# A change to a kernel

A Trainium2 kernel in raw Bass. Each change is traced through the code before it is run; then its result is given, and at the end why.

## The inputs

The reference program's inputs, by name, type and shape:

~~~text
L0_attn_x: float32 [8, 1024, 128]
L0_attn_W_in: float32 [512, 128]
L0_attn_W_conv: float32 [256, 1, 4]
L0_attn_b_conv: float32 [256]
L0_attn_W_xproj: float32 [40, 256]
L0_attn_W_dt: float32 [256, 8]
L0_attn_b_dt: float32 [256]
L0_attn_A_log: float32 [256, 16]
L0_attn_D: float32 [256]
L0_attn_W_out: float32 [128, 256]
L0_ffn_w_gate: int32 [384, 128]
L0_ffn_w_up: int32 [384, 128]
L0_ffn_w_down: int32 [128, 384]
~~~

## The kernel

This version passes the check below. Parts that the changes do not touch are left out, as marked.

~~~python
import concourse.bass as bass
from concourse import mybir
from contextlib import ExitStack
def mamba_block_and_gated_ffn(
    nc: bass.Bass,
    x_in: bass.AP,
    W_in: bass.AP,
    W_conv: bass.AP,
    b_conv: bass.AP,
    W_xproj: bass.AP,
    W_dt: bass.AP,
    b_dt: bass.AP,
    A_log: bass.AP,
    D_skip: bass.AP,
    W_out: bass.AP,
    w_gate: bass.AP,
    w_up: bass.AP,
    w_down: bass.AP,
    out: bass.AP,
):
    fp32 = mybir.dt.float32
    bf16 = mybir.dt.bfloat16
    int32 = mybir.dt.int32
    ALU = mybir.AluOpType
    ACT = mybir.ActivationFunctionType
    BATCH, SEQ, DIM = x_in.shape
    DI = W_dt.shape[0]
    R = W_dt.shape[1]
    NS = A_log.shape[1]
    HID = w_gate.shape[0]
    TAPS = W_conv.shape[2]
    SCALE = 1.0 / 127.0
    EPS = 1e-5
    LN_SHIFT = 2.0 ** -22
    P = 128
    T = 512
    TT = T // P
    CPB = SEQ // T
    CHUNKS = BATCH * CPB
    DT = DI // P
    HT = HID // P
    GD = P // NS
    CB = 4
    QPT = P // 32 * 4 // CB
    QUADS = DT * QPT
    GROUPS = QUADS * CB
    PARTS = 3
    HALO = TAPS - 1
    RING = 4
    assert CPB == 2 and DIM == P and GD == 8 and QUADS == 8
    x_v = x_in.rearrange("b (c a p) d -> (b c) p a d", c=CPB, p=P)
    out_v = out.rearrange("b (c a p) d -> (b c) p a d", c=CPB, p=P)
    ctx = ExitStack()
    with ctx:
        def sb(name, shape, dt=fp32):
            return ctx.enter_context(nc.sbuf_tensor(name, shape, dt))
        def sem(name):
            return ctx.enter_context(nc.semaphore(name))
        CONV, RES, BW, CW, OW, GW, UW, DW = 0, 8, 10, 12, 14, 16, 19, 22
        NW = 25
        dbu = sb("dbu", [P, RING, CB, T])
        dbu_flat = dbu[:, :, :, :].rearrange("p r c t -> p (r c t)")
        w_rows = dbu_flat[:, 0:NW * P].rearrange("p (w m) -> p w m", m=P)
        w_int = dbu_flat[:, NW * P:(2 * NW - GW) * P].bitcast(int32).rearrange("p (w m) -> p w m", m=P)
        w_in_rows = sb("w_in_rows", [P, DT, P])
        conv_w = sb("conv_w", [P, DT, TAPS])
        alog_rows = sb("alog_rows", [GROUPS, P])
        wx_dt = sb("wx_dt", [R, DI])
        wdt_T = sb("wdt_T", [R, DI])
        bconv = sb("bconv", [P, DT])
        bdt = sb("bdt", [P, DT])
        dskip = sb("dskip", [P, DT])
        wT = sb("wT", [P, NW, P])
        w_delta = sb("w_delta", [P, DT, DI])
        a_exp = sb("a_exp", [P, GROUPS])
        a_neg = sb("a_neg", [P, GROUPS])
        ident = sb("ident", [P, P])
        sel = sb("sel", [P, QPT, PARTS, 32])
        rep = sb("rep", [PARTS * 32, QPT, P], bf16)
        eps_col = sb("eps_col", [P, 1])
        one_col = sb("one_col", [P, 1])
        zero_col = sb("zero_col", [P, 1])
        x_t = sb("x_t", [P, 2, TT, P])
        x_again = sb("x_again", [P, 2, TT, P])
        stats_seen = sb("stats_seen", [P, 1])
        stats1 = sb("stats1", [P, TT, 6])
        mv1 = sb("mv1", [P, TT, 2])
        lnv1 = sb("lnv1", [P, TT])
        rstd1 = sb("rstd1", [P, TT])
# ... lines 90 to 96 left out
        e_dt = sb("e_dt", [P, DT, T])
        s_dt = sb("s_dt", [P, DT, T])
# ... lines 99 to 117 left out
        banks = [ctx.enter_context(nc.psum_tensor(f"bank{i}", [P, T], fp32)) for i in range(8)]
        dA = banks[0:4]
        c_bank, y_bank, w0, w1 = banks[4:8]
        weights_in = sem("weights_in")
        consts_set = sem("consts_set")
        sel_step = sem("sel_step")
        w_scaled = sem("w_scaled")
        wT_made = sem("wT_made")
        wT_kept = sem("wT_kept")
        wdelta_made = sem("wdelta_made")
        a_done = sem("a_done")
        setup_done = sem("setup_done")
        x_loaded = [sem(f"x_loaded{i}") for i in range(2)]
# ... lines 131 to 137 left out
        xT_kept = sem("xT_kept")
# ... lines 139 to 144 left out
        dexp_done = sem("dexp_done")
        dabs_done = sem("dabs_done")
        dkept = sem("dkept")
        dfactor_done = sem("dfactor_done")
# ... lines 149 to 152 left out
        delta_done = sem("delta_done")
# ... lines 154 to 188 left out
        LOADS = 15
        def over_chunks(eng, chunk):
            def batch(b, first, last):
                for c in range(CPB):
                    chunk(b * CPB + c, c, not (last and c == CPB - 1), not last,
                          not (first and c == 0), not first)
            batch(0, True, False)
            with eng.Fori(1, BATCH - 1) as b:
                batch(b, False, False)
            batch(BATCH - 1, False, True)
        def stack_count(k, par):
            return 8 * PARTS * CB * (k - par + 2)
        def x_count(k, par):
            return 8 * (k - par + 2)
        @block.sync
        def _(sp):
            sp.dma_start(w_in_rows[:, :, :], W_in[0:DI, :].rearrange("(t p) m -> p t m", p=P)).then_inc(weights_in, 16)
            sp.dma_start(w_rows[:, RES:RES + DT, :], W_in[DI:2 * DI, :].rearrange("(t p) m -> p t m", p=P)).then_inc(weights_in, 16)
            sp.dma_start(conv_w[:, :, :], W_conv.rearrange("(t p) o k -> p t (o k)", p=P)).then_inc(weights_in, 16)
            sp.dma_start(alog_rows[:, :], A_log.rearrange("(g l) n -> g (l n)", g=GROUPS)).then_inc(weights_in, 16)
            sp.dma_start(wx_dt[:, :], W_xproj[0:R, :]).then_inc(weights_in, 16)
            sp.dma_start(wdt_T[:, :], W_dt.rearrange("d r -> r d"), allow_slow_non_contiguous=True).then_inc(weights_in, 16)
            for col, vec in ((bconv, b_conv), (bdt, b_dt), (dskip, D_skip)):
                sp.dma_start(col[:, :], vec.rearrange("(t p) -> p t", p=P), allow_slow_non_contiguous=True).then_inc(weights_in, 16)
            for at, row in ((BW, R), (CW, R + NS)):
                rows = W_xproj[row:row + NS, :].rearrange("n (t m) -> n t m", t=DT)
                sp.dma_start(w_rows[:, at:at + DT, :], rows.unsqueeze(0).broadcast_to([GD, NS, DT, P])).then_inc(weights_in, 16)
            sp.dma_start(w_rows[:, OW:OW + DT, :], W_out.rearrange("m (t p) -> m t p", p=P)).then_inc(weights_in, 16)
            sp.dma_start(w_int[:, 0:HT, :], w_gate.rearrange("(t p) m -> p t m", p=P)).then_inc(weights_in, 16)
            sp.dma_start(w_int[:, HT:2 * HT, :], w_up.rearrange("(t p) m -> p t m", p=P)).then_inc(weights_in, 16)
            sp.dma_start(w_int[:, 2 * HT:3 * HT, :], w_down.rearrange("m (t p) -> m t p", p=P)).then_inc(weights_in, 16)
            def load_x(k, par):
                sp.dma_start(x_t[:, par, :, :], x_v[k, :, :, :]).then_inc(x_loaded[par], 16)
            def reload_x(k, par):
                sp.dma_start(x_again[:, par, :, :], x_v[k, :, :, :]).then_inc(x_reloaded[par], 16)
            def spread_du(par, q):
                tile, sub, slot = q // QPT, q % QPT, q % RING
                for c in range(CB):
                    row = 32 * c + GD * sub
                    sp.dma_start(dbu[:, slot, c, :],
                                 du[row:row + GD, par, tile, :].unsqueeze(1).broadcast_to([GD, NS, T]))\
                      .then_inc(du_spread[slot], 16)
            def stack_delta(par, j):
                for c in range(CB):
                    sp.dma_start(stack[32 * j:32 * j + 32, par, c, :, :],
                                 part[j][32 * c:32 * c + 32, :, :]).then_inc(stacked[par], 16)
            def store(k, par):
                sp.wait_ge(fin_done, k + 1)
                sp.dma_start(out_v[k, :, :, :], fin[:, par, :, :]).then_inc(stored[par], 16)
            load_x(0, 0)
            load_x(1, 1)
            sp.wait_ge(du_done, 1)
            spread_du(0, 0)
            for j in range(PARTS):
                sp.wait_ge((part0_done, part1_done, part2_done)[j], 1)
                stack_delta(0, j)
            spread_du(0, 1)
            spread_du(0, 2)
            spread_du(0, 3)
            def chunk(k, par, has_next, has_after_next, has_previous, has_before_previous):
                nxt = 1 - par
                if has_after_next:
                    sp.wait_ge(norm1_done, k + 1)
                    load_x(k + 2, par)
                if has_previous and not (isinstance(k, int) and k == 1):
                    sp.wait_ge(x2_done, k - 1)
                reload_x(k, par)
                for s in range(RING, QUADS):
                    sp.wait_ge(scan_done, GROUPS * k + CB * (s - RING + 1))
                    spread_du(par, s)
                    if s == RING and has_before_previous:
                        store(k - 2, par)
                if has_next:
                    sp.wait_ge(weights_in, 16 * LOADS)
                    sp.wait_ge(du_done, k + 2)
                    sp.wait_ge(scan_done, GROUPS * k + CB * (RING + 1))
                    spread_du(nxt, 0)
                    sp.wait_ge(part0_done, k + 2)
                    stack_delta(nxt, 0)
                    sp.wait_ge(part1_done, k + 2)
                    stack_delta(nxt, 1)
                    sp.wait_ge(part2_done, k + 2)
                    stack_delta(nxt, 2)
                    for s in range(1, RING):
                        sp.wait_ge(scan_done, GROUPS * k + CB * (s + RING + 1))
                        spread_du(nxt, s)
            over_chunks(sp, chunk)
            store(CHUNKS - 2, 0)
            store(CHUNKS - 1, 1)
            for par in range(2):
                sp.wait_ge(stored[par], 16 * CHUNKS // 2)
        @block.gpsimd
        def _(pool):
            nc.gpsimd.memset(ident[:, :], 0.0).then_inc(sel_step, 1)
            nc.gpsimd.memset(sel[:, :, :, :], 1.0).then_inc(sel_step, 1)
            nc.gpsimd.memset(eps_col[:, :], EPS).then_inc(consts_set, 1)
            nc.gpsimd.memset(one_col[:, :], 1.0 + LN_SHIFT).then_inc(consts_set, 1)
            nc.gpsimd.memset(zero_col[:, :], 0.0).then_inc(consts_set, 1)
            nc.gpsimd.memset(xT[:, 0:HALO], 0.0).then_inc(consts_set, 1)
            pool.wait_ge(sel_step, 2)
            nc.gpsimd.affine_select(out=ident[:, :], in_=ident[:, :], compare_op=ALU.not_equal, fill=1.0,
                                    base=0, pattern=[[-1, P]], channel_multiplier=1).then_inc(consts_set, 1)
            nc.gpsimd.affine_select(out=sel[:, :, :, :], in_=sel[:, :, :, :], compare_op=ALU.is_ge, fill=0.0,
                                    base=0, pattern=[[P, QPT], [0, PARTS], [-NS, 32]], channel_multiplier=1)\
              .then_inc(sel_step, 1)
            pool.wait_ge(sel_step, 3)
            nc.gpsimd.affine_select(out=sel[:, :, :, :], in_=sel[:, :, :, :], compare_op=ALU.is_ge, fill=0.0,
                                    base=NS - 1, pattern=[[-P, QPT], [0, PARTS], [NS, 32]], channel_multiplier=-1)\
              .then_inc(consts_set, 1)
            def times_b(k, par, s, turn):
                slot = s % RING
                pool.wait_ge(du_spread[slot], 16 * CB * turn)
                if s == 0:
                    pool.wait_ge(b_kept, k + 1)
                nc.gpsimd.tensor_tensor(dbu[:, slot, :, :], dbu[:, slot, :, :],
                                        b_rep[:, par, :].unsqueeze(1).broadcast_to([P, CB, T]), ALU.mult)\
                  .then_inc(dbu_done, 1)
            def times_e(k):
                pool.wait_ge(dfactor_done, k + 1)
                nc.gpsimd.tensor_tensor(s_dt[:, :, :], s_dt[:, :, :], e_dt[:, :, :], ALU.mult).then_inc(dsquare_done, 1)
            def add_relu(k):
                pool.wait_ge(dlog_done, k + 1)
                if not (isinstance(k, int) and k < 1):
                    pool.wait_ge(part0_done, k)
                nc.gpsimd.tensor_tensor(delta[:, :, :], relu_dt[:, :, :], s_dt[:, :, :], ALU.add).then_inc(delta_done, 1)
            def times_u(k, par):
                pool.wait_ge(delta_done, k + 1)
                if not (isinstance(k, int) and k < 2):
                    pool.wait_ge(dbu_done, QUADS * (k - 1))
                nc.gpsimd.tensor_tensor(du[:, par, :, :], delta[:, :, :], u_res[:, par, 0:DT, :], ALU.mult)\
                  .then_inc(du_done, 1)
            def first_rest(k):
                pool.wait_ge(part0_done, k + 1)
                nc.gpsimd.tensor_tensor(rest[:, :, :], delta[:, :, :], part[0][:, :, :], ALU.subtract)\
                  .then_inc(rest_done, 1)
            def last_part(k, par):
                pool.wait_ge(part1_done, k + 1)
                if not (isinstance(k, int) and k < 1):
                    pool.wait_ge(stacked[1 - par], stack_count(k - 1, 1 - par))
                nc.gpsimd.tensor_tensor(part[2][:, :, :], rest[:, :, :], part[1][:, :, :], ALU.subtract)\
                  .then_inc(part2_done, 1)
# ... lines 330 to 335 left out
            times_b(0, 0, 1, 1)
            def chunk(k, par, has_next, has_after_next, has_previous, has_before_previous):
                for s in range(QUADS):
                    if has_next and s == 2:
                        times_e(k + 1)
                    if has_next and s == 3:
                        add_relu(k + 1)
                    if has_next and s == 4:
                        times_u(k + 1, 1 - par)
                        first_rest(k + 1)
                    if has_next and s == 5:
                        last_part(k + 1, 1 - par)
                    if s + 2 < QUADS:
                        times_b(k, par, s + 2, 2 * k + (s + 2) // RING + 1)
                    elif has_next:
                        times_b(k + 1, 1 - par, s + 2 - QUADS, 2 * k + 3)
            over_chunks(pool, chunk)
        @block.scalar
        def _(act):
            act.wait_ge(consts_set, 6)
            act.wait_ge(wT_kept, 7)
            nc.scalar.activation(a_exp[:, :], a_exp[:, :], ACT.Exp).then_inc(a_done, 1)
            def exps(k, s):
                tile, sub = s // QPT, s % QPT
                for c in range(CB):
                    g = tile * QPT * CB + QPT * c + sub
                    act.wait_ge(delta_spread, GROUPS * k + CB * s + c + 1)
                    nc.scalar.activation(dA[c][:, :], dA[c][:, :], ACT.Exp, scale=a_neg[:, g:g + 1]).then_inc(dA_done, 1)
            def rstd(k, mv_done, mv, lnv, lnv_done, r, r_done):
                act.wait_ge(mv_done, k + 1)
                nc.scalar.activation(lnv[:, :], mv[:, :, 1], ACT.Ln, bias=eps_col[:, 0:1]).then_inc(lnv_done, 1)
                act.wait_ge(lnv_done, k + 1)
                nc.scalar.activation(r[:, :], lnv[:, :], ACT.Exp, scale=-0.5).then_inc(r_done, 1)
            def keep_xT(k, par):
                act.wait_ge(xT_made, k + 1)
                nc.scalar.activation(xT[:, HALO + T * par:HALO + T * par + T], w0[:, :], ACT.Copy).then_inc(xT_kept, 1)
            def keep_pre(k, i):
                act.wait_ge(pre_made, 4 * k + i + 1)
                if i < DT:
                    nc.scalar.activation(pre[:, i, :], (w1, w0, w1, w1)[i][:, :], ACT.Identity,
                                         bias=bconv[:, i:i + 1]).then_inc(pre_kept, 1)
                else:
                    nc.scalar.activation(pre[:, i, :], (w1, w0, w1, w1)[i][:, :], ACT.Copy).then_inc(pre_kept, 1)
            def silu_u(k, par):
                act.wait_ge(pre_kept, 4 * k + 4)
                if not (isinstance(k, int) and k < 2):
                    act.wait_ge(y_done, DT * (k - 1))
                nc.scalar.activation(u_res[:, par, :, :], pre[:, :, :], ACT.Silu).then_inc(u_done, 1)
            def keep_b(k, par):
                act.wait_ge(b_made, k + 1)
                if not (isinstance(k, int) and k < 2):
                    act.wait_ge(dbu_done, QUADS * (k - 1))
                nc.scalar.activation(b_rep[:, par, :], w1[:, :], ACT.Copy).then_inc(b_kept, 1)
            def keep_draw(k, i):
                act.wait_ge(draw_made, DT * k + i + 1)
                nc.scalar.activation(a_dt[:, i, :], (w0, w1)[i][:, :], ACT.Abs, bias=bdt[:, i:i + 1]).then_inc(dabs_done, 1)
                nc.scalar.activation(relu_dt[:, i, :], (w0, w1)[i][:, :], ACT.Relu, bias=bdt[:, i:i + 1]).then_inc(dkept, 1)
            def exp_delta(k):
                act.wait_ge(dabs_done, DT * (k + 1))
                nc.scalar.activation(e_dt[:, :, :], a_dt[:, :, :], ACT.Exp, scale=-1.0).then_inc(dexp_done, 1)
            def ln_delta(k):
                nc.scalar.activation(a_dt[:, :, :], e_dt[:, :, :], ACT.Ln, bias=one_col[:, 0:1]).then_inc(dln_done, 1)
            def first_part(k, par):
                act.wait_ge(delta_done, k + 1)
                if not (isinstance(k, int) and k < 1):
                    act.wait_ge(stacked[1 - par], stack_count(k - 1, 1 - par))
                nc.scalar.activation(part[0][:, :, :], delta[:, :, :], ACT.Copy).then_inc(part0_done, 1)
            def second_part(k):
                act.wait_ge(rest_done, k + 1)
                nc.scalar.activation(part[1][:, :, :], rest[:, :, :], ACT.Copy).then_inc(part1_done, 1)
            def keep_x2T(k):
                act.wait_ge(x2T_made, k + 1)
                nc.scalar.activation(x2T[:, :], w1[:, :], ACT.Copy).then_inc(x2T_kept, 1)
            def keep_gate(k, i):
                act.wait_ge(gate_made, HT * k + i + 1)
                nc.scalar.activation(ffn_h[:, i, :], (w0, w1)[i % 2][:, :], ACT.Copy).then_inc(gate_kept, 1)
            def silu_gate(k):
                act.wait_ge(gate_kept, HT * (k + 1))
                nc.scalar.activation(ffn_h[:, :, :], ffn_h[:, :, :], ACT.Silu).then_inc(gate_done, 1)
            def norm1(k):
                rstd(k, mv1_done, mv1, lnv1, lnv1_done, rstd1, rstd1_done)
            def norm2(k):
                rstd(k, mv2_done, mv2, lnv2, lnv2_done, rstd2, rstd2_done)
            def exp_and_ln_table():
                nc.scalar.preload_act_table_set("natural_log_exp_and_others")
            exp_and_ln_table()
            act.wait_ge(setup_done, 1)
            norm1(0)
            keep_xT(0, 0)
            norm1(1)
            for i in range(4):
                keep_pre(0, i)
            silu_u(0, 0)
            exp_and_ln_table()
            keep_b(0, 0)
            keep_draw(0, 0)
            keep_draw(0, 1)
            exp_delta(0)
            act.wait_ge(dexp_done, 1)
            ln_delta(0)
            keep_xT(1, 1)
            first_part(0, 0)
            second_part(0)
            for i in range(4):
                keep_pre(1, i)
            exps(0, 0)
            def chunk(k, par, has_next, has_after_next, has_previous, has_before_previous):
                for s in range(QUADS):
                    if s == 1 and has_after_next:
                        norm1(k + 2)
                    if s == 2 and has_previous:
                        norm2(k - 1)
                    if s + 1 < QUADS:
                        exps(k, s + 1)
                    elif has_next:
                        exps(k + 1, 0)
                    if s == 0 and has_next:
                        silu_u(k + 1, 1 - par)
                        exp_and_ln_table()
                    if s == 1 and has_next:
                        keep_b(k + 1, 1 - par)
                        keep_draw(k + 1, 0)
                        keep_draw(k + 1, 1)
                        exp_delta(k + 1)
                        act.wait_ge(dexp_done, k + 2)
                        ln_delta(k + 1)
                    if s == 2 and has_after_next:
                        keep_xT(k + 2, par)
                    if s == 3 and has_previous:
                        keep_x2T(k - 1)
                        for i in range(HT):
                            keep_gate(k - 1, i)
                        silu_gate(k - 1)
                        exp_and_ln_table()
                    if s == 4:
                        if has_next:
                            first_part(k + 1, 1 - par)
                        if has_after_next:
                            keep_pre(k + 2, 0)
                    if s == 5:
                        if has_after_next:
                            keep_pre(k + 2, 1)
                        if has_next:
                            second_part(k + 1)
                        if has_after_next:
                            keep_pre(k + 2, 2)
                    if s == 7 and has_after_next:
                        keep_pre(k + 2, 3)
            over_chunks(act, chunk)
            norm2(CHUNKS - 1)
            keep_x2T(CHUNKS - 1)
            for i in range(HT):
                keep_gate(CHUNKS - 1, i)
            silu_gate(CHUNKS - 1)
        @block.vector
        def _(dve):
            dve.wait_ge(weights_in, 16 * LOADS)
            for i in range(DT):
                for tap in range(TAPS):
                    nc.vector.tensor_scalar(w_rows[:, CONV + TAPS * i + tap, :], w_in_rows[:, i, :],
                                            conv_w[:, i, tap:tap + 1], None, ALU.mult).then_inc(w_scaled, 1)
            nc.vector.tensor_scalar(w_rows[:, GW:NW, :], w_int[:, :, :], SCALE, None, ALU.mult).then_inc(w_scaled, 1)
            for i in range(6):
                dve.wait_ge(wT_made, i + 1)
                nc.vector.tensor_copy(wT[:, 4 * i:4 * i + 4, :].rearrange("p a b -> p (a b)"), banks[i][:, :])\
                  .then_inc(wT_kept, 1)
            dve.wait_ge(wT_made, 7)
            nc.vector.tensor_copy(wT[:, NW - 1, :], banks[6][:, 0:P])
            nc.vector.tensor_copy(a_exp[:, :], banks[6][:, P:P + GROUPS]).then_inc(wT_kept, 1)
            dve.wait_ge(wT_made, 8)
            nc.vector.tensor_copy(rep[:, :, :].rearrange("p a b -> p (a b)"), banks[7][0:PARTS * 32, :]).then_inc(wT_kept, 1)
            dve.wait_ge(wdelta_made, 1)
            nc.vector.tensor_copy(w_delta[:, :, :].rearrange("p a b -> p (a b)"), banks[0][:, :]).then_inc(wT_kept, 1)
            dve.wait_ge(a_done, 1)
            nc.vector.tensor_scalar(a_neg[:, :], a_exp[:, :], -1.0, None, ALU.mult).then_inc(setup_done, 1)
            def scans(k, par, s):
                slot = s % RING
                dve.wait_ge(dbu_done, QUADS * k + s + 1)
                if par and s == 0:
                    dve.wait_ge(carried, QUADS // 2 * (k - par) + QUADS)
                for c in range(CB):
                    start = carry[:, s, c:c + 1] if par else 0.0
                    dve.wait_ge(dA_done, GROUPS * k + CB * s + c + 1)
                    nc.vector.tensor_tensor_scan(h[:, s % 2, c, :], dA[c][:, :], dbu[:, slot, c, :], start,
                                                 ALU.mult, ALU.add).then_inc(scan_done, 1)
            def times_c(k, par, s):
                dve.wait_ge(scan_done, GROUPS * k + CB * (s + 1))
                if not par:
                    nc.vector.tensor_copy(carry[:, s, :], h[:, s % 2, :, T - 1]).then_inc(carried, 1)
                if s == 0:
                    dve.wait_ge(c_made, k + 1)
                if not (isinstance(k, int) and k == 0 and s < 2):
                    dve.wait_ge(sum_done, QUADS * k + s - 1)
                nc.vector.tensor_tensor(hc[:, s % 2, :, :], h[:, s % 2, :, :],
                                        c_bank[:, :].unsqueeze(1).broadcast_to([P, CB, T]), ALU.mult).then_inc(hc_done, 1)
            def gate_y(k, par, i):
                dve.wait_ge(sum_done, QUADS * k + QPT * (i + 1))
                nc.vector.scalar_tensor_tensor(out=y_skip[:, :], in0=u_res[:, par, i, :], scalar=dskip[:, i:i + 1],
                                               in1=y_bank[:, :], op0=ALU.mult, op1=ALU.add).then_inc(skip_done, 1)
                dve.wait_ge(skip_done, DT * k + i + 1)
                if not (isinstance(k, int) and k < 1):
                    dve.wait_ge(mix_made, k)
                nc.vector.tensor_tensor(y_gated[:, i, :], y_skip[:, :], u_res[:, par, DT + i, :], ALU.mult)\
                  .then_inc(y_done, 1)
            def layer_stats(k, x_of, stats, stats_done, mv, mv_done):
                for a in range(TT):
                    nc.vector.bn_stats(stats[:, a, :], x_of(a)).then_inc(stats_done, 1)
                dve.wait_ge(stats_done, TT * (k + 1))
                nc.vector.tensor_copy(stats_seen[:, :], stats[:, TT - 1, 0:1])
                for a in range(TT):
                    last = nc.vector.bn_aggr(mv[:, a, :], stats[:, a, :])
                last.then_inc(mv_done, 1)
            def layer_norm(k, x_of, mv, r, r_done, y, y_done_sem):
                dve.wait_ge(r_done, k + 1)
                for a in range(TT):
                    last = nc.vector.tensor_scalar(y[:, a, :], x_of(a), mv[:, a, 0:1], r[:, a:a + 1],
                                                   ALU.subtract, ALU.mult)
                last.then_inc(y_done_sem, 1)
            def stats_1(k, par):
                dve.wait_ge(x_loaded[par], x_count(k, par))
                if not (isinstance(k, int) and k < 1):
                    dve.wait_ge(norm1_done, k)
                layer_stats(k, lambda a: x_t[:, par, a, :], stats1, stats1_done, mv1, mv1_done)
            def norm_1(k, par):
                if not (isinstance(k, int) and k < 1):
                    dve.wait_ge(xT_made, k)
                layer_norm(k, lambda a: x_t[:, par, a, :], mv1, rstd1, rstd1_done, xn, norm1_done)
            def add_mix(k, par):
                dve.wait_ge(mix_made, k + 1)
                dve.wait_ge(x_reloaded[par], x_count(k, par))
                if not (isinstance(k, int) and k < 1):
                    dve.wait_ge(fin_done, k)
                nc.vector.tensor_tensor(x2[:, :, :], x_again[:, par, :, :],
                                        w0[:, :].rearrange("p (a b) -> p a b", a=TT), ALU.add).then_inc(x2_done, 1)
            def stats_2(k):
                dve.wait_ge(x2_done, k + 1)
                layer_stats(k, lambda a: x2[:, a, :], stats2, stats2_done, mv2, mv2_done)
            def norm_2(k):
                layer_norm(k, lambda a: x2[:, a, :], mv2, rstd2, rstd2_done, x2n, norm2_done)
            def series_factor(k):
                dve.wait_ge(dexp_done, k + 1)
                nc.vector.tensor_scalar(s_dt[:, :, :], e_dt[:, :, :], 1.0 / 3.0, -0.5, ALU.mult, ALU.add)\
                  .then_inc(dfactor_done, 1)
            def softplus(k):
                dve.wait_ge(dsquare_done, k + 1)
                nc.vector.scalar_tensor_tensor(out=s_dt[:, :, :], in0=s_dt[:, :, :], scalar=1.0, in1=e_dt[:, :, :],
                                               op0=ALU.add, op1=ALU.mult).then_inc(dseries_done, 1)
                dve.wait_ge(dseries_done, k + 1)
                dve.wait_ge(dln_done, k + 1)
                nc.vector.tensor_tensor(s_dt[:, :, :], s_dt[:, :, :], a_dt[:, :, :], ALU.min).then_inc(dlog_done, 1)
            def times_up(k, i):
                dve.wait_ge(up_made, HT * k + i + 1)
                if i == 0:
                    dve.wait_ge(gate_done, k + 1)
                nc.vector.tensor_tensor(ffn_h[:, i, :], ffn_h[:, i, :], (w0, w1)[i % 2][:, :], ALU.mult)\
                  .then_inc(ffn_h_done, 1)
            def finish(k, par):
                dve.wait_ge(down_made, k + 1)
                if not (isinstance(k, int) and k < 2):
                    dve.wait_ge(stored[par], x_count(k - 2, par))
                nc.vector.tensor_tensor(fin[:, par, :, :], x2[:, :, :],
                                        w1[:, :].rearrange("p (a b) -> p a b", a=TT), ALU.add).then_inc(fin_done, 1)
            stats_1(0, 0)
            norm_1(0, 0)
            stats_1(1, 1)
            norm_1(1, 1)
            series_factor(0)
            softplus(0)
            def chunk(k, par, has_next, has_after_next, has_previous, has_before_previous):
                for s in range(QUADS):
                    scans(k, par, s)
                    if s == 0 and has_previous:
                        gate_y(k - 1, 1 - par, 1)
                    times_c(k, par, s)
                    if s == 4:
                        gate_y(k, par, 0)
                    if s == 0:
                        if has_before_previous:
                            finish(k - 2, par)
                        if has_after_next:
                            stats_1(k + 2, par)
                    if s == 1:
                        if has_previous:
                            add_mix(k - 1, 1 - par)
                            stats_2(k - 1)
                        if has_after_next:
                            norm_1(k + 2, par)
                    if s == 2:
                        if has_next:
                            series_factor(k + 1)
                        if has_previous:
                            norm_2(k - 1)
                    if s == 3 and has_next:
                        softplus(k + 1)
                    if s == 6 and has_previous:
                        times_up(k - 1, 0)
                        times_up(k - 1, 1)
                    if s == 7 and has_previous:
                        times_up(k - 1, 2)
# ... lines 635 to 640 left out
            norm_2(last)
            for i in range(HT):
                times_up(last, i)
            finish(last, 1)
        @block.tensor
        def _(pe):
            pe.wait_ge(weights_in, 16 * LOADS)
            pe.wait_ge(consts_set, 6)
            pe.wait_ge(w_scaled, DT * TAPS + 1)
            for i in range(6):
                for j in range(4):
                    last = nc.tensor.transpose(banks[i][:, P * j:P * j + P], w_rows[:, 4 * i + j, :], ident[:, :])
                last.then_inc(wT_made, 1)
            nc.tensor.transpose(banks[6][:, 0:P], w_rows[:, NW - 1, :], ident[:, :])
            nc.tensor.transpose(banks[6][:, P:P + GROUPS], alog_rows[:, :], ident[0:GROUPS, 0:GROUPS]).then_inc(wT_made, 1)
            for q in range(QPT):
                last = nc.tensor.transpose(banks[7][0:PARTS * 32, P * q:P * q + P],
                                           sel[:, q, :, :].rearrange("p a b -> p (a b)"), ident[:, :])
            last.then_inc(wT_made, 1)
            pe.wait_ge(wT_kept, 1)
            for i in range(DT):
                last = nc.tensor.matmul(banks[0][:, DI * i:DI * i + DI], wx_dt[:, P * i:P * i + P], wdt_T[:, :],
                                        start=True, stop=True)
            last.then_inc(wdelta_made, 1)
            pe.wait_ge(wT_kept, 9)
            def bank_free(sem_, n):
                pe.wait_ge(sem_, n)
            def transpose_x(k):
                pe.wait_ge(norm1_done, k + 1)
                for a in range(TT):
                    last = nc.tensor.transpose(w0[:, P * a:P * a + P], xn[:, a, :], ident[:, :])
                last.then_inc(xT_made, 1)
            def project_pre(k, par, i):
                if i == 0:
                    pe.wait_ge(xT_kept, k + 1)
                bank = (w1, w0, w1, w1)[i]
                at = T * par
                if i < DT:
                    for tap in range(TAPS):
                        last = nc.tensor.matmul(bank[:, :], wT[:, CONV + TAPS * i + tap, :], xT[:, at + tap:at + tap + T],
                                                start=(tap == 0), stop=(tap == TAPS - 1))
                else:
                    last = nc.tensor.matmul(bank[:, :], wT[:, RES + i - DT, :], xT[:, at + HALO:at + HALO + T],
                                            start=True, stop=True)
                last.then_inc(pre_made, 1)
            def project_b(k, par):
                pe.wait_ge(u_done, k + 1)
                for i in range(DT):
                    last = nc.tensor.matmul(w1[:, :], wT[:, BW + i, :], u_res[:, par, i, :],
                                            start=(i == 0), stop=(i == DT - 1))
                last.then_inc(b_made, 1)
            def project_delta(k, par, i):
                for j in range(DT):
                    last = nc.tensor.matmul((w0, w1)[i][:, :], w_delta[:, j, P * i:P * i + P], u_res[:, par, j, :],
                                            start=(j == 0), stop=(j == DT - 1))
                last.then_inc(draw_made, 1)
            def project_c(k, par):
                if not (isinstance(k, int) and k == 0):
                    pe.wait_ge(hc_done, QUADS * k)
                for i in range(DT):
                    last = nc.tensor.matmul(c_bank[:, :], wT[:, CW + i, :], u_res[:, par, i, :],
                                            start=(i == 0), stop=(i == DT - 1))
                last.then_inc(c_made, 1)
            def spread_delta(k, par, s):
                tile, sub = s // QPT, s % QPT
                if s == 0:
                    pe.wait_ge(stacked[par], stack_count(k, par))
                for c in range(CB):
                    if not (isinstance(k, int) and k == 0 and s == 0):
                        pe.wait_ge(scan_done, GROUPS * k + CB * (s - 1) + c + 1)
                    nc.tensor.matmul(dA[c][:, :], rep[:, sub, :], stack[:, par, c, tile, :],
                                     start=True, stop=True).then_inc(delta_spread, 1)
            def sum_states(k, s):
                sub = s % QPT
                pe.wait_ge(hc_done, QUADS * k + s + 1)
                if sub == 0 and not (isinstance(k, int) and k == 0 and s == 0):
                    pe.wait_ge(skip_done, DT * k + s // QPT)
                for c in range(CB):
                    last = nc.tensor.matmul(y_bank[32 * c:32 * c + 32, :], sel[:, sub, 0, :], hc[:, s % 2, c, :],
                                            start=(sub == 0), stop=(sub == QPT - 1))
                last.then_inc(sum_done, 1)
            def project_mix(k):
                pe.wait_ge(y_done, DT * (k + 1))
                for a in range(TT):
                    for i in range(DT):
                        last = nc.tensor.matmul(w0[:, P * a:P * a + P], y_gated[:, i, P * a:P * a + P], wT[:, OW + i, :],
                                                start=(i == 0), stop=(i == DT - 1))
                last.then_inc(mix_made, 1)
            def transpose_x2(k):
                pe.wait_ge(norm2_done, k + 1)
                for a in range(TT):
                    last = nc.tensor.transpose(w1[:, P * a:P * a + P], x2n[:, a, :], ident[:, :])
                last.then_inc(x2T_made, 1)
            def project_gate(k, i):
                if i == 0:
                    pe.wait_ge(x2T_kept, k + 1)
                nc.tensor.matmul((w0, w1)[i % 2][:, :], wT[:, GW + i, :], x2T[:, :], start=True, stop=True)\
                  .then_inc(gate_made, 1)
            def project_up(k, i):
                nc.tensor.matmul((w0, w1)[i % 2][:, :], wT[:, UW + i, :], x2T[:, :], start=True, stop=True)\
                  .then_inc(up_made, 1)
            def project_down(k):
                pe.wait_ge(ffn_h_done, HT * (k + 1))
                for a in range(TT):
                    for i in range(HT):
                        last = nc.tensor.matmul(w1[:, P * a:P * a + P], ffn_h[:, i, P * a:P * a + P], wT[:, DW + i, :],
                                                start=(i == 0), stop=(i == HT - 1))
                last.then_inc(down_made, 1)
            transpose_x(0)
            project_pre(0, 0, 0)
            project_pre(0, 0, 1)
            bank_free(pre_kept, 1)
            project_pre(0, 0, 2)
            bank_free(pre_kept, 3)
            project_pre(0, 0, 3)
            project_b(0, 0)
# ... lines 757 to 769 left out
            spread_delta(0, 0, 0)
            def chunk(k, par, has_next, has_after_next, has_previous, has_before_previous):
                nxt = 1 - par
                for s in range(QUADS):
# ... lines 774 to 866 left out
_INS = ['L0_attn_x', 'L0_attn_W_in', 'L0_attn_W_conv', 'L0_attn_b_conv', 'L0_attn_W_xproj', 'L0_attn_W_dt',
        'L0_attn_b_dt', 'L0_attn_A_log', 'L0_attn_D', 'L0_attn_W_out', 'L0_ffn_w_gate', 'L0_ffn_w_up', 'L0_ffn_w_down']
_OUT_SHAPE = (8, 1024, 128)
def kernel(**inputs):
# ... lines 871 to 876 left out
    for name in _INS:
        a = _np.ascontiguousarray(inputs[name])
        arrays[f"in_{name}"] = a
        args.append(nc.dram_tensor(f"in_{name}", a.shape, _mybir.dt.from_np(a.dtype), kind="ExternalInput").ap())
    args.append(nc.dram_tensor("out_0", _OUT_SHAPE, _mybir.dt.float32, kind="ExternalOutput").ap())
# ... lines 882 to 885 left out
~~~

## The check

Each version is built for the chip and then run in the instruction-level simulator with its race detector on. The run must end, and the outputs must be finite and agree with the reference within bounds. A version can fail by a data race, a semaphore race, a deadlock, NaN or inf, wrong values, a read of memory that it has not written, or a refusal by the build. The simulator fills memory that was never written with NaN and refuses most reads of bytes that still belong to an earlier tile.

## Change 1, to the kernel above

~~~diff
--- before.py
+++ after.py
@@ -80,6 +80,7 @@
         eps_col = sb("eps_col", [P, 1])
         one_col = sb("one_col", [P, 1])
         zero_col = sb("zero_col", [P, 1])
+        half_col = sb("half_col", [P, 1])
         x_t = sb("x_t", [P, 2, TT, P])
         x_again = sb("x_again", [P, 2, TT, P])
         stats_seen = sb("stats_seen", [P, 1])
@@ -202,6 +203,9 @@
             return 8 * (k - par + 2)
         @block.sync
         def _(sp):
+            def load_x(k, par):
+                sp.dma_start(x_t[:, par, :, :], x_v[k, :, :, :]).then_inc(x_loaded[par], 16)
+            load_x(0, 0)
             sp.dma_start(w_in_rows[:, :, :], W_in[0:DI, :].rearrange("(t p) m -> p t m", p=P)).then_inc(weights_in, 16)
             sp.dma_start(w_rows[:, RES:RES + DT, :], W_in[DI:2 * DI, :].rearrange("(t p) m -> p t m", p=P)).then_inc(weights_in, 16)
             sp.dma_start(conv_w[:, :, :], W_conv.rearrange("(t p) o k -> p t (o k)", p=P)).then_inc(weights_in, 16)
@@ -217,8 +221,7 @@
             sp.dma_start(w_int[:, 0:HT, :], w_gate.rearrange("(t p) m -> p t m", p=P)).then_inc(weights_in, 16)
             sp.dma_start(w_int[:, HT:2 * HT, :], w_up.rearrange("(t p) m -> p t m", p=P)).then_inc(weights_in, 16)
             sp.dma_start(w_int[:, 2 * HT:3 * HT, :], w_down.rearrange("m (t p) -> m t p", p=P)).then_inc(weights_in, 16)
-            def load_x(k, par):
-                sp.dma_start(x_t[:, par, :, :], x_v[k, :, :, :]).then_inc(x_loaded[par], 16)
+            load_x(1, 1)
             def reload_x(k, par):
                 sp.dma_start(x_again[:, par, :, :], x_v[k, :, :, :]).then_inc(x_reloaded[par], 16)
             def spread_du(par, q):
@@ -235,8 +238,6 @@
             def store(k, par):
                 sp.wait_ge(fin_done, k + 1)
                 sp.dma_start(out_v[k, :, :, :], fin[:, par, :, :]).then_inc(stored[par], 16)
-            load_x(0, 0)
-            load_x(1, 1)
             sp.wait_ge(du_done, 1)
             spread_du(0, 0)
             for j in range(PARTS):
@@ -284,6 +285,7 @@
             nc.gpsimd.memset(eps_col[:, :], EPS).then_inc(consts_set, 1)
             nc.gpsimd.memset(one_col[:, :], 1.0 + LN_SHIFT).then_inc(consts_set, 1)
             nc.gpsimd.memset(zero_col[:, :], 0.0).then_inc(consts_set, 1)
+            nc.gpsimd.memset(half_col[:, :], -0.5).then_inc(consts_set, 1)
             nc.gpsimd.memset(xT[:, 0:HALO], 0.0).then_inc(consts_set, 1)
             pool.wait_ge(sel_step, 2)
             nc.gpsimd.affine_select(out=ident[:, :], in_=ident[:, :], compare_op=ALU.not_equal, fill=1.0,
@@ -352,9 +354,6 @@
             over_chunks(pool, chunk)
         @block.scalar
         def _(act):
-            act.wait_ge(consts_set, 6)
-            act.wait_ge(wT_kept, 7)
-            nc.scalar.activation(a_exp[:, :], a_exp[:, :], ACT.Exp).then_inc(a_done, 1)
             def exps(k, s):
                 tile, sub = s // QPT, s % QPT
                 for c in range(CB):
@@ -393,6 +392,12 @@
             def exp_delta(k):
                 act.wait_ge(dabs_done, DT * (k + 1))
                 nc.scalar.activation(e_dt[:, :, :], a_dt[:, :, :], ACT.Exp, scale=-1.0).then_inc(dexp_done, 1)
+            def series_factor(k):
+                act.wait_ge(dexp_done, k + 1)
+                if not (isinstance(k, int) and k < 1):
+                    act.wait_ge(delta_done, k)
+                nc.scalar.activation(s_dt[:, :, :], e_dt[:, :, :], ACT.Identity, bias=half_col[:, 0:1],
+                                     scale=1.0 / 3.0).then_inc(dfactor_done, 1)
             def ln_delta(k):
                 nc.scalar.activation(a_dt[:, :, :], e_dt[:, :, :], ACT.Ln, bias=one_col[:, 0:1]).then_inc(dln_done, 1)
             def first_part(k, par):
@@ -419,9 +424,11 @@
             def exp_and_ln_table():
                 nc.scalar.preload_act_table_set("natural_log_exp_and_others")
             exp_and_ln_table()
-            act.wait_ge(setup_done, 1)
+            act.wait_ge(consts_set, 7)
             norm1(0)
             keep_xT(0, 0)
+            act.wait_ge(wT_kept, 7)
+            nc.scalar.activation(a_exp[:, :], a_exp[:, :], ACT.Exp).then_inc(a_done, 1)
             norm1(1)
             for i in range(4):
                 keep_pre(0, i)
@@ -431,13 +438,14 @@
             keep_draw(0, 0)
             keep_draw(0, 1)
             exp_delta(0)
-            act.wait_ge(dexp_done, 1)
+            series_factor(0)
             ln_delta(0)
             keep_xT(1, 1)
             first_part(0, 0)
             second_part(0)
             for i in range(4):
                 keep_pre(1, i)
+            act.wait_ge(setup_done, 1)
             exps(0, 0)
             def chunk(k, par, has_next, has_after_next, has_previous, has_before_previous):
                 for s in range(QUADS):
@@ -457,7 +465,7 @@
                         keep_draw(k + 1, 0)
                         keep_draw(k + 1, 1)
                         exp_delta(k + 1)
-                        act.wait_ge(dexp_done, k + 2)
+                        series_factor(k + 1)
                         ln_delta(k + 1)
                     if s == 2 and has_after_next:
                         keep_xT(k + 2, par)
@@ -489,25 +497,6 @@
             silu_gate(CHUNKS - 1)
         @block.vector
         def _(dve):
-            dve.wait_ge(weights_in, 16 * LOADS)
-            for i in range(DT):
-                for tap in range(TAPS):
-                    nc.vector.tensor_scalar(w_rows[:, CONV + TAPS * i + tap, :], w_in_rows[:, i, :],
-                                            conv_w[:, i, tap:tap + 1], None, ALU.mult).then_inc(w_scaled, 1)
-            nc.vector.tensor_scalar(w_rows[:, GW:NW, :], w_int[:, :, :], SCALE, None, ALU.mult).then_inc(w_scaled, 1)
-            for i in range(6):
-                dve.wait_ge(wT_made, i + 1)
-                nc.vector.tensor_copy(wT[:, 4 * i:4 * i + 4, :].rearrange("p a b -> p (a b)"), banks[i][:, :])\
-                  .then_inc(wT_kept, 1)
-            dve.wait_ge(wT_made, 7)
-            nc.vector.tensor_copy(wT[:, NW - 1, :], banks[6][:, 0:P])
-            nc.vector.tensor_copy(a_exp[:, :], banks[6][:, P:P + GROUPS]).then_inc(wT_kept, 1)
-            dve.wait_ge(wT_made, 8)
-            nc.vector.tensor_copy(rep[:, :, :].rearrange("p a b -> p (a b)"), banks[7][0:PARTS * 32, :]).then_inc(wT_kept, 1)
-            dve.wait_ge(wdelta_made, 1)
-            nc.vector.tensor_copy(w_delta[:, :, :].rearrange("p a b -> p (a b)"), banks[0][:, :]).then_inc(wT_kept, 1)
-            dve.wait_ge(a_done, 1)
-            nc.vector.tensor_scalar(a_neg[:, :], a_exp[:, :], -1.0, None, ALU.mult).then_inc(setup_done, 1)
             def scans(k, par, s):
                 slot = s % RING
                 dve.wait_ge(dbu_done, QUADS * k + s + 1)
@@ -572,10 +561,6 @@
                 layer_stats(k, lambda a: x2[:, a, :], stats2, stats2_done, mv2, mv2_done)
             def norm_2(k):
                 layer_norm(k, lambda a: x2[:, a, :], mv2, rstd2, rstd2_done, x2n, norm2_done)
-            def series_factor(k):
-                dve.wait_ge(dexp_done, k + 1)
-                nc.vector.tensor_scalar(s_dt[:, :, :], e_dt[:, :, :], 1.0 / 3.0, -0.5, ALU.mult, ALU.add)\
-                  .then_inc(dfactor_done, 1)
             def softplus(k):
                 dve.wait_ge(dsquare_done, k + 1)
                 nc.vector.scalar_tensor_tensor(out=s_dt[:, :, :], in0=s_dt[:, :, :], scalar=1.0, in1=e_dt[:, :, :],
@@ -597,9 +582,27 @@
                                         w1[:, :].rearrange("p (a b) -> p a b", a=TT), ALU.add).then_inc(fin_done, 1)
             stats_1(0, 0)
             norm_1(0, 0)
+            dve.wait_ge(weights_in, 16 * LOADS)
+            for i in range(DT):
+                for tap in range(TAPS):
+                    nc.vector.tensor_scalar(w_rows[:, CONV + TAPS * i + tap, :], w_in_rows[:, i, :],
+                                            conv_w[:, i, tap:tap + 1], None, ALU.mult).then_inc(w_scaled, 1)
+            nc.vector.tensor_scalar(w_rows[:, GW:NW, :], w_int[:, :, :], SCALE, None, ALU.mult).then_inc(w_scaled, 1)
+            for i in range(6):
+                dve.wait_ge(wT_made, i + 1)
+                nc.vector.tensor_copy(wT[:, 4 * i:4 * i + 4, :].rearrange("p a b -> p (a b)"), banks[i][:, :])\
+                  .then_inc(wT_kept, 1)
+            dve.wait_ge(wT_made, 7)
+            nc.vector.tensor_copy(wT[:, NW - 1, :], banks[6][:, 0:P])
+            nc.vector.tensor_copy(a_exp[:, :], banks[6][:, P:P + GROUPS]).then_inc(wT_kept, 1)
+            dve.wait_ge(wT_made, 8)
+            nc.vector.tensor_copy(rep[:, :, :].rearrange("p a b -> p (a b)"), banks[7][0:PARTS * 32, :]).then_inc(wT_kept, 1)
+            dve.wait_ge(wdelta_made, 1)
+            nc.vector.tensor_copy(w_delta[:, :, :].rearrange("p a b -> p (a b)"), banks[0][:, :]).then_inc(wT_kept, 1)
+            dve.wait_ge(a_done, 1)
+            nc.vector.tensor_scalar(a_neg[:, :], a_exp[:, :], -1.0, None, ALU.mult).then_inc(setup_done, 1)
             stats_1(1, 1)
             norm_1(1, 1)
-            series_factor(0)
             softplus(0)
             def chunk(k, par, has_next, has_after_next, has_previous, has_before_previous):
                 for s in range(QUADS):
@@ -621,8 +624,6 @@
                         if has_after_next:
                             norm_1(k + 2, par)
                     if s == 2:
-                        if has_next:
-                            series_factor(k + 1)
                         if has_previous:
                             norm_2(k - 1)
                     if s == 3 and has_next:
@@ -644,25 +645,6 @@
             finish(last, 1)
         @block.tensor
         def _(pe):
-            pe.wait_ge(weights_in, 16 * LOADS)
-            pe.wait_ge(consts_set, 6)
-            pe.wait_ge(w_scaled, DT * TAPS + 1)
-            for i in range(6):
-                for j in range(4):
-                    last = nc.tensor.transpose(banks[i][:, P * j:P * j + P], w_rows[:, 4 * i + j, :], ident[:, :])
-                last.then_inc(wT_made, 1)
-            nc.tensor.transpose(banks[6][:, 0:P], w_rows[:, NW - 1, :], ident[:, :])
-            nc.tensor.transpose(banks[6][:, P:P + GROUPS], alog_rows[:, :], ident[0:GROUPS, 0:GROUPS]).then_inc(wT_made, 1)
-            for q in range(QPT):
-                last = nc.tensor.transpose(banks[7][0:PARTS * 32, P * q:P * q + P],
-                                           sel[:, q, :, :].rearrange("p a b -> p (a b)"), ident[:, :])
-            last.then_inc(wT_made, 1)
-            pe.wait_ge(wT_kept, 1)
-            for i in range(DT):
-                last = nc.tensor.matmul(banks[0][:, DI * i:DI * i + DI], wx_dt[:, P * i:P * i + P], wdt_T[:, :],
-                                        start=True, stop=True)
-            last.then_inc(wdelta_made, 1)
-            pe.wait_ge(wT_kept, 9)
             def bank_free(sem_, n):
                 pe.wait_ge(sem_, n)
             def transpose_x(k):
@@ -746,7 +728,27 @@
                         last = nc.tensor.matmul(w1[:, P * a:P * a + P], ffn_h[:, i, P * a:P * a + P], wT[:, DW + i, :],
                                                 start=(i == 0), stop=(i == HT - 1))
                 last.then_inc(down_made, 1)
+            pe.wait_ge(consts_set, 8)
             transpose_x(0)
+            pe.wait_ge(weights_in, 16 * LOADS)
+            pe.wait_ge(w_scaled, DT * TAPS + 1)
+            for i in range(6):
+                for j in range(4):
+                    last = nc.tensor.transpose(banks[i][:, P * j:P * j + P], w_rows[:, 4 * i + j, :], ident[:, :])
+                last.then_inc(wT_made, 1)
+            bank_free(xT_kept, 1)
+            nc.tensor.transpose(banks[6][:, 0:P], w_rows[:, NW - 1, :], ident[:, :])
+            nc.tensor.transpose(banks[6][:, P:P + GROUPS], alog_rows[:, :], ident[0:GROUPS, 0:GROUPS]).then_inc(wT_made, 1)
+            for q in range(QPT):
+                last = nc.tensor.transpose(banks[7][0:PARTS * 32, P * q:P * q + P],
+                                           sel[:, q, :, :].rearrange("p a b -> p (a b)"), ident[:, :])
+            last.then_inc(wT_made, 1)
+            pe.wait_ge(wT_kept, 1)
+            for i in range(DT):
+                last = nc.tensor.matmul(banks[0][:, DI * i:DI * i + DI], wx_dt[:, P * i:P * i + P], wdt_T[:, :],
+                                        start=True, stop=True)
+            last.then_inc(wdelta_made, 1)
+            pe.wait_ge(wT_kept, 9)
             project_pre(0, 0, 0)
             project_pre(0, 0, 1)
             bank_free(pre_kept, 1)
~~~

### Trace

1. The diff, hunk by hunk.
   - Adds SBUF tensor `half_col`, `[P, 1]` fp32.
   - sync: `load_x` is defined first, `load_x(0, 0)` precedes the weight loads, and `load_x(1, 1)` follows them (`x_t`, `x_loaded`).
   - gpsimd: one more memset, of `half_col` to -0.5, incrementing `consts_set`.
   - scalar: the `a_exp` Exp and its `wT_kept` wait leave the head and land after `keep_xT(0, 0)`. The head now waits `consts_set` 7. The `setup_done` wait moves before `exps(0, 0)`.
   - scalar: new `series_factor` writes `s_dt` and increments `dfactor_done`. It replaces the explicit `dexp_done` waits before `ln_delta`.
   - vector: the weight setup moves after `norm_1(0, 0)`, and `series_factor` and its two calls go.
   - tensor: the weight transposes move after `transpose_x(0)`, with `pe.wait_ge(consts_set, 8)` in front and `bank_free(xT_kept, 1)` before `banks[6]`.

2. `half_col`: 4 bytes of payload per partition. The space total cannot be formed with declarations left out, and the growth is small. Its writer is the gpsimd memset; its reader is scalar's `bias=half_col[:, 0:1]`, after scalar's `act.wait_ge(consts_set, 7)`. Whether 7 covers that memset depends on the count in step 4.

3. Loads. `load_x(0, 0)` raises `x_loaded[0]` to 16 and `load_x(1, 1)` raises `x_loaded[1]` to 16. `x_count(0, 0)` = 8·(0-0+2) = 16 and `x_count(1, 1)` = 8·(1-1+2) = 16, so each wait is for a full DMA on its own semaphore. The weights still number six, then three vectors, two broadcasts, `W_out` and three integer matrices: 15 = `LOADS`, so 240 is reachable. The reordering is sound.

4. Does `consts_set` reach what its waiters ask? The increments on gpsimd, in order: `eps_col` 1, `one_col` 2, `zero_col` 3, `half_col` 4, `xT[:, 0:HALO]` 5, the `affine_select` of `ident` 6, the last `affine_select` of `sel` 7. The memsets of `ident` and `sel` and the first select of `sel` go to `sel_step`. Before the change the same list gave 6, and both old waits asked for 6. Now the total is 7. Scalar asks for 7: met once all seven are complete, so `half_col` and `eps_col` are written. Tensor asks for `pe.wait_ge(consts_set, 8)`: one above the total.

5. Could an unprinted line supply the eighth? The unchanged gap in the gpsimd block, lines 330 to 335, is six lines before `times_b(0, 0, 1, 1)`. The chunk-0 calls not otherwise printed there are `times_e(0)`, `add_relu(0)`, `times_u(0, 0)`, `first_rest(0)`, `last_part(0, 0)` and `times_b(0, 0, 0, 1)`, which are exactly six. Each of the helpers increments its own semaphore, none `consts_set`. The first, `times_e(0)`, waits `dfactor_done` 1, which needs scalar's `exp_delta(0)` and so tensor's projections. The tensor gap at 757 to 769 and the vector gap at 635 to 640 come after the blocked work. The contents are partly left out, but the printed increments give 7, and the old wait for 6 matched all of the old ones.

6. What runs before the stall? Vector: `stats_1(0, 0)` waits `x_loaded[0]` 16, writes `stats1`, waits `stats1_done` 4, and writes `mv1`. Scalar's `norm1(0)` waits `mv1_done` 1, computes `lnv1`, waits `lnv1_done` 1, and writes `rstd1`. Vector's `norm_1(0, 0)` waits `rstd1_done` 1, writes `xn`, and raises `norm1_done` to 1. Vector then waits `weights_in` 240, scales 8 conv blocks and the integer block, so `w_scaled` reaches 9, and waits `wT_made` 1. Scalar's `keep_xT(0, 0)` waits `xT_made` 1. Tensor is parked on `consts_set` 8 ahead of `transpose_x(0)`, which alone would raise `xT_made`. Sync waits `du_done` 1; gpsimd needs the chunk-0 delta. Every engine waits on work behind tensor's first line, so nothing can move.

7. Is there a race in that short prefix that would be reported earlier? The scale of `w_int` into `w_rows[:, GW:NW, :]` writes the columns from 19·128 to 25·128, while `w_int` starts at 25·128: disjoint. `load_x(1, 1)` writes slot 1 of `x_t` while vector reads slot 0: disjoint. `xn` and `mv1` have semaphore-ordered readers in chunk 0. PSUM has not been touched at all. No earlier fault shows.

8. The remaining places. `w0` is `banks[6]`, since `banks[4:8]` names `c_bank, y_bank, w0, w1`. `transpose_x(0)` writes it and `keep_xT(0, 0)` reads it; `bank_free(xT_kept, 1)` holds the weight transposes into `banks[6]` until that read is complete. Banks 0 to 5 are distinct from it. Tensor's `wT_kept` 9 comes after vector has emptied all of them. That part closes.

9. Does the moved `a_exp` form a cycle of its own? `wT_kept` 7 is the `a_exp` copy out of `banks[6]`; it needs `xT_kept` 1, which scalar issues before the Exp. Vector then waits `a_done` 1 and writes `a_neg`, and only afterwards runs `stats_1(1, 1)`, which scalar's `norm1(1)` needs after the Exp. The chain is acyclic. `a_neg` is first read in `exps(0, 0)`, after `setup_done` 1.

10. The new scalar `series_factor`: `out = func(scale * in + bias)` with Identity gives e/3 - 1/2, the old arithmetic, and a scale immediate with a `[P, 1]` bias matches the operands the Trainium skill's ScalarE page names. `act.wait_ge(dexp_done, k + 1)` precedes it, so the Exp output is complete, and the same wait still stands ahead of `ln_delta`, which overwrites `a_dt`. The overwrite of `s_dt` for k = 1 waits `delta_done` 1, the `add_relu` of chunk 0 that last read it; in the last trip, k = 15, it waits 15. For k = 0 there is no earlier reader. This place is ordered.

11. Weighing. The moves are otherwise guarded, and the new `banks[6]` sharing and `s_dt` overwrite have their waits. The one fault is certain on every schedule: tensor's first instruction needs `consts_set` at 8 while the seven printed increments stop at 7. It is met before any PSUM write, and no race or bad value comes before it. The forecast is a hang with tensor waiting for ever and the other four engines behind it.

Verdict before the run: it deadlocks (chance of passing: 2 in 100).

### Result

The version deadlocked.

~~~text
DeadlockException: Deadlock detected!
simulate(): machine quiescent with 33 timeline(s) still parked — deadlock:
  core 0 I-1706: parked on SemWait { wait: SyncWait { sync_type: semaphore, id: 104, ant_name: Some("wT_made"), wait_mode: sem_ge_imm, wait_value: Some(1), wait_reg: None }, receive_overhead_ns: 7 }
  core 0 I-2936: parked on SemWait { wait: SyncWait { sync_type: semaphore, id: 101, ant_name: Some("consts_set"), wait_mode: sem_ge_imm, wait_value: Some(8), wait_reg: None }, receive_overhead_ns: 12 }
  core 0 I-534: parked on SemWait { wait: SyncWait { sync_type: semaphore, id: 129, ant_name: Some("dfactor_done"), wait_mode: sem_ge_imm, wait_value: Some(1), wait_reg: None }, receive_overhead_ns: 35 }
[cut]
~~~

## Trying a fix

Step 4 found this fault: I-2936 is parked on `consts_set` with wait value 8, while gpsimd makes seven increments. I-1706 on `wT_made` 1 and I-534 on `dfactor_done` 1 are waits behind it; the rest of the message is cut.

~~~diff
--- before.py
+++ after.py
@@ -729,5 +729,5 @@
                                                 start=(i == 0), stop=(i == HT - 1))
                 last.then_inc(down_made, 1)
-            pe.wait_ge(consts_set, 8)
+            pe.wait_ge(consts_set, 7)
             transpose_x(0)
             pe.wait_ge(weights_in, 16 * LOADS)
~~~

Seven is the whole count, so tensor starts only after `ident` and `sel` are finished, and `transpose_x(0)` can then raise `xT_made`. Scalar already waits for 7. The order around `banks[6]`, `a_exp` and `s_dt` now runs for the first time; its printed waits close. The risk left is in left-out lines, such as the chunk loop of tensor. Chance of passing: 91 in 100.

The patched version passed the check.

The run confirms that seven increments meet the wait and that no second fault shows in the simulator; the patched version was not run on a chip. The patch cures the fault: tensor still waits for all the constants, and it gives up no overlap and no part of the change. Scalar's wait is already 7, so no other printed place needs mending. No run tested the moved hunks one at a time.

## Why change 1 failed

A wait for at least a count is never met when the count is above the sum of all increments of its semaphore. The rule comes from the code's arithmetic. Before the change the gpsimd block made six increments and both waiters asked for 6, so the wait covered each constant and could be met. The new memset adds one, while tensor's wait rose by two. A chip would hang too: the Trainium skill's page on debugging hangs lists an unsatisfiable semaphore wait as a usual cause.

The trace in hindsight. The forecast was right, and step 4 decided it.

Step 5 rested on left-out lines: its six calls before `times_b(0, 0, 1, 1)` were a guess. The wait on `dfactor_done` 1 fits its `times_e(0)`, and the two runs together show that the count reaches 7 and not 8 before tensor starts.

The patched version keeps the shared `banks[6]`, the moved `a_exp` and the scalar `series_factor`, so the simulator finds no fault in what steps 8, 9 and 10 closed. That the deadlock was what the run reported agrees with step 7's finding of no earlier race.

One number in step 7 is wrong: `GW` is 16 (19 is `UW`), so the scale writes the columns from 16·128 to 25·128. `w_int` still starts at 25·128, so the two are disjoint as the step says, and the forecast does not change.

To carry over. When a change adds or removes an increment of a semaphore, or alters a wait on it, recount every increment of that semaphore and compare the sum with each waiter separately, since here one waiter had 7 and the other 8.
